# A change to a kernel

A Trainium2 kernel in raw Bass. Each change is traced through the code before it is run; then its result is given, and at the end why.

## The inputs

From the reference program:

~~~python
kernel_name = 'mk_macaron_d1_jaxref_r4_628b62'
_drawn_inputs = setup_inputs
def setup_inputs(seed: int=0):
    np.random.seed(seed)
    _w = jnp.asarray
    def _L0_attn_setup():
        import jax, jax.numpy as jnp
        import numpy as np
        N_HEAD = 16
        EPS = 1e-05
        ROPE_BASE = 10000.0
        key = jax.random.key(seed)
        ks = jax.random.split(key, 6)
        B, T, C = (2, 512, 256)
        s = 0.02
        return {'x': jax.random.normal(ks[0], (B, T, C), dtype=jnp.float32), 'wq': jax.random.normal(ks[1], (C, C), dtype=jnp.float32) * s, 'wk': jax.random.normal(ks[2], (C, C), dtype=jnp.float32) * s, 'wv': jax.random.normal(ks[3], (C, C), dtype=jnp.float32) * s, 'wproj': jax.random.normal(ks[4], (C, C), dtype=jnp.float32) * s, 'g_rms': jnp.ones((C // N_HEAD,), dtype=jnp.float32)}
    _L0_attn_in = _L0_attn_setup()
    def _L0_ffn_setup():
        import jax, jax.numpy as jnp
        import numpy as np
        D_MODEL = 256
        EXPERT_DIM = 1024
        N_EXPERTS = 8
        CAP_FACTOR = 0.5
        key = jax.random.key(seed)
        ks = jax.random.split(key, 7)
        inp = {'input': jax.random.normal(ks[0], (4, 1024, D_MODEL), dtype=jnp.float32), 'w_switch': jax.random.normal(ks[1], (D_MODEL, N_EXPERTS), dtype=jnp.float32) * 0.02, 'b_switch': jnp.zeros((N_EXPERTS,), jnp.float32), 'w1': jax.random.normal(ks[2], (N_EXPERTS, D_MODEL, EXPERT_DIM), dtype=jnp.float32) * 0.02, 'b1': jnp.zeros((N_EXPERTS, EXPERT_DIM), jnp.float32), 'w2': jax.random.normal(ks[3], (N_EXPERTS, EXPERT_DIM, D_MODEL), dtype=jnp.float32) * 0.02, 'b2': jnp.zeros((N_EXPERTS, D_MODEL), jnp.float32)}
        return inp
    _L0_ffn_in = _L0_ffn_setup()
    _d = {'L0_attn_x': _L0_attn_in['x'], 'L0_attn_wq': _L0_attn_in['wq'], 'L0_attn_wk': _L0_attn_in['wk'], 'L0_attn_wv': _L0_attn_in['wv'], 'L0_attn_wproj': _L0_attn_in['wproj'], 'L0_attn_g_rms': _L0_attn_in['g_rms'], 'L0_ffn_w_switch': _L0_ffn_in['w_switch'], 'L0_ffn_b_switch': _L0_ffn_in['b_switch'], 'L0_ffn_w1': _L0_ffn_in['w1'], 'L0_ffn_b1': _L0_ffn_in['b1'], 'L0_ffn_w2': _L0_ffn_in['w2'], 'L0_ffn_b2': _L0_ffn_in['b2']}
    _x0 = _d['L0_attn_x']
    _d['L0_attn_x'] = jax.random.normal(jax.random.fold_in(jax.random.key(seed), 1), (8, 1024, 256), dtype=_x0.dtype)
    del _x0
    return _d
def setup_inputs(seed=0):
    import zlib
    import numpy as np
    out = dict(_drawn_inputs(seed))
    spreads = {'L0_attn_g_rms': (1.0, 0.6),
     'L0_ffn_b_switch': (0.0, 0.1),
     'L0_ffn_b1': (0.0, 0.1),
     'L0_ffn_b2': (0.0, 0.1)}
    factors = {'L0_attn_wq': 4.119, 'L0_attn_wk': 4.151, 'L0_attn_wv': 2.873}
    for name, (base, spread) in spreads.items():
        noise = np.random.default_rng([zlib.crc32(name.encode()), seed]).standard_normal(out[name].shape)
        drawn = base * np.exp(spread * noise) if base else spread * noise
        out[name] = jnp.asarray(drawn.astype(out[name].dtype))
    for name, factor in factors.items():
        out[name] = (out[name] * factor).astype(out[name].dtype)
    return out
~~~

## The kernel

This version passes the check below. Parts that the changes do not touch are left out, as marked.

~~~python
import numpy as np
import concourse.bass as bass
from concourse import mybir
from collections import namedtuple
from contextlib import ExitStack
F32 = mybir.dt.float32
F32R = mybir.dt.float32r
BF16 = mybir.dt.bfloat16
I32 = mybir.dt.int32
ALU = mybir.AluOpType
ACT = mybir.ActivationFunctionType
AX = mybir.AxisListType
D = 256
H = 16
HD = 16
SEQ = 1024
NE = 8
HID = 1024
EPS = 1e-5
PIECE_Q = (0, 0, 1)
PIECE_K = (0, 1, 0)
ROWS_S, ROWS_ST = 49, 51
ROW, SENT = 516, 260
XC, SCC, TKC, MUC, RSC = 256, 512, 513, 514, 515
RELU_DVE = (3, 6)
UNIT = 16
BATCH = 64
LAG = 20
LATE = 2
HEADS, HEADS_ALONE = (1, 3, 0, 2), (0, 1, 2, 3)
RECIP = 21
EARLY = 12
XT_AT = (9, 10, 11, 12)
QK_AT = (16, 18, 20, 22, 24, 26, 28, 30)
ROOT_AT = (24, 32)
VALUES_AT = (52, 54, 56, 57)
PIECES = ((29, 0, 0), (31, 0, 1), (37, 0, 2), (39, 0, 3), (41, 1, 0), (43, 1, 1), (45, 1, 2), (47, 1, 3))
PIECES_0 = ((40, 0, 0), (41, 0, 2), (42, 1, 0), (43, 1, 2), (0, 1, 1), (1, 1, 3), (2, 0, 1), (4, 0, 3))
BEGIN = {1: 4, 2: 55, **{b: BATCH * (b - 1) - EARLY for b in range(3, 8)}}
PROJ_AT = (32, 33, 34, 35, 36, 37, 38, 39)
Way = namedtuple("Way", "stats mean inverse bias normal transposes turned logits logits_out back shift exp softmax "
                        "onehot count counted slots own settle scatter")
FIRST = (
# ... lines 44 to 76 left out
FIRST_END = 242
LEAVE = 43
LATER = Way(stats=[LEAVE - 8 + i for i in range(8)], mean=LEAVE, inverse=LEAVE, bias=LEAVE,
            normal=[LEAVE + 1 + i for i in range(4)], transposes=[LEAVE + t for t in (3, 4, 6, 8)],
            turned=[LEAVE + t for t in (3, 4, 6, 8)], logits=LEAVE + 10, logits_out=LEAVE + 10, back=LEAVE + 11,
            shift=LEAVE + 12, exp=LEAVE + 13, softmax=LEAVE + 14, onehot=LEAVE + 16, count=LEAVE + 19,
            counted=LEAVE + 19, slots=LEAVE + 20, own=LEAVE + 18,
            settle=[LEAVE + 23 + i for i in range(4)], scatter=[LEAVE + 27 + i for i in range(8)])
LAST = LEAVE + 35
AGAIN = (1, 48, 30, 2, 22, 6, 9)
AGAIN_AT = {17: 7, 18: 7, 19: 7, 20: 5}
RING = (4, 5, 6)
V_BANK = 7
RING_ALONE = (4, 5, 6, 1, 2, 3)
PRE, POST = 6, 7
class Own:
    def __init__(self, sem):
        self.sem, self.n = sem, 0
    def out(self, inst):
        inst.then_inc(self.sem, 1)
        self.n += 1
    def wait(self, e):
        e.wait_ge(self.sem, self.n)
class Side:
    def __init__(self):
        self.live = []
    def begin(self, base, gen):
        at = next(gen, None)
        if at is not None:
            self.live.append([base, base + at, gen])
    def run(self, n):
        for s in self.live:
            while s[1] is not None and s[1] <= n:
                at = next(s[2], None)
                s[1] = None if at is None else s[0] + at
        self.live = [s for s in self.live if s[1] is not None]
def way_of(c, NB):
    return LATER if c >= NB else FIRST[c]
def values_at(b, g):
    return VALUES_AT[g] - (4 if b == 2 else 0) if b else BATCH - 5 + g
def pieces(b, first=0, count=8):
    table = PIECES if b else PIECES_0
    for k in range(first, first + count):
        at, hf, j = table[k]
        yield k, at, hf, j, sum(p[1] == hf for p in table[:k])
def prepare(side, n, b, pre_x, split, values=None):
    side.begin(n, pre_x(b))
    side.begin(n, split(b) if b else split(b, 0, 4))
    if values is not None:
        for g in range(4):
            side.begin(n, values(b, g))
def build_program(nc, NB, x_in, wqkv, wproj, gq, wsw, bsw, w1, b1, w2, b2, cst, out):
    T = NB * SEQ
    NT = T // 128
    CAP = T // (2 * NE)
    CT = CAP // 128
    SLOTS = NE * CAP
    NU = NB * 4
    NS = NU * UNIT
    buf_d = [nc.dram_tensor(f"buf{i}", (SLOTS, SENT), F32, kind="Internal").ap() for i in range(2)]
    x2_d = nc.dram_tensor("x2d", (T, D), F32, kind="Internal").ap()
    after_d = [x2_d, out]
    rs_d = [nc.dram_tensor(f"rs{i}", (4, SEQ), F32, kind="Internal").ap() for i in range(2)]
    qs_d = [nc.dram_tensor(f"qs{i}", (2, 2 * D, SEQ), F32, kind="Internal").ap() for i in range(2)]
    ctx = ExitStack()
    with ctx:
        def sb(name, shape, dt=F32):
            return ctx.enter_context(nc.sbuf_tensor(name, shape, dt))
        def sem(name):
            return ctx.enter_context(nc.semaphore(name))
        def sems(name, n):
            return [sem(f"{name}{i}") for i in range(n)]
        QX = sb("QX", [128, 8, ROW])
        XTH = sb("XTH", [128, 2, SEQ], F32R)
# ... lines 151 to 153 left out
        XTP = nc.alloc_sbuf_tensor_at("XTP", [128, 2, SEQ], F32, offset=xt_at)
        XTL = nc.alloc_sbuf_tensor_at("XTL", [128, 2, SEQ], F32R, offset=xt_at)
        LT = sb("LT", [128, 256])
        CST = sb("CST", [128, 256 + NT + 64 + 64 + 128])
        CC = CST[:, 0:128].rearrange("p (t d) -> p t d", t=8)
        SS_ = CST[:, 128:256].rearrange("p (t d) -> p t d", t=8)
        TOK = CST[:, 256:256 + NT]
        o = 256 + NT
        DESC = CST[:, o:o + 64].rearrange("p (t e) -> p t e", e=8)
        ECAP = CST[:, o + 64:o + 128].rearrange("p (t e) -> p t e", e=8)
        IDN = CST[:, o + 128:o + 256]
        TRI = sb("TRI", [128, 128], BF16)
        ONES = sb("ONES", [128, 128], BF16)
        NEGH = sb("NEGH", [128, 32])
        GQ = sb("GQ", [128, 2, 16])
        TA = sb("TA", [128, 8, 2, 16])
        TB = sb("TB", [128, 8, 2, 16])
        WQH = sb("WQH", [128, 2, 768], F32R)
# ... lines 172 to 174 left out
        WQKV = nc.alloc_sbuf_tensor_at("WQKV", [128, 2, 768], F32, offset=wq_at)
        WQL = nc.alloc_sbuf_tensor_at("WQL", [128, 2, 768], F32R, offset=wq_at)
        WP = sb("WP", [128, 2, D])
        WSW = sb("WSW", [128, 2, 32])
        BSW = sb("BSW", [128, NE])
        B1 = sb("B1", [128, NE, 8])
        ST6 = sb("ST6", [128, 3, 8, 6])
        MV = sb("MV", [128, 3, 8, 2])
        VE = sb("VE", [128, 3, 8])
        SM = [sb(f"SM{i}", [128, 11, 64]) for i in range(2)]
        OHB = sb("OHB", [128, 3, 8, 8], BF16)
        CB = sb("CB", [128, 8], BF16)
        CF = sb("CF", [128, 2, 8])
        IDX = sb("IDX", [128, 2, NT], I32)
        NMX = sb("NMX", [128, 2, 32])
        MT = sb("MT", [32, 2, 2, 128], F32R)
        MR = sb("MR", [32, 2, 128])
        RS = sb("RS", [128, 3, 8])
        NB_ = sb("NB", [128, 3, 8])
        AB = sb("AB", [128, 2, 2, 8])
        RQ = sb("RQ", [128, 2, 128])
        RY = sb("RY", [128, 2, 128])
        RT = sb("RT", [128, 2, 128])
        RC = sb("RC", [128, 2, 32])
# ... lines 199 to 203 left out
        def put(name, shape, dt=F32, here=None):
            off = at[0] if here is None else here
            n = int(np.prod(shape[1:])) * (2 if dt == BF16 else 4) // 4
            if here is None:
                at[0] += n
            assert off + n <= words, (name, off, n)
            return nc.alloc_sbuf_tensor_at(name, shape, dt, offset=arena_at + 4 * off)
        def put2(name, shape):
            here = at[0]
            return put(name, shape), put(name + "R", shape, F32R, here=here)
        QK = put("QK", [128, 3, 512])
        T3 = put("T3", [128, 512])
        SQ = put("SQ", [128, 512])
        qr_at = at[0]
        QR = put("QR", [128, 8, 512])
        PX = put("PX", [128, 8, 256], here=qr_at + 2048)
        HI = put("HI", [128, 2, 512], F32R)
        R1, LO = put2("R1", [128, 2, 512])
        V17 = [put(f"V17{i}", [128, 8, H, 17]) for i in range(2)]
        QF = [put(f"QF{i}", [128, 2048], F32R) for i in range(3)]
        KF = [put(f"KF{i}", [128, 2048], F32R) for i in range(3)]
        PB = [put(f"PB{i}", [128, 2048]) for i in range(3)]
        YU = put("YU", [128, 2, 512])
        YT = put("YT", [128, 2, 1024])
        SB = put("SB", [128, 1024])
# ... lines 229 to 233 left out
        ZW = 4 * SENT
        ZT = put("ZT", [128, ZW])
        TRIF = put("TRIF", [128, 128])
        ONESF = put("ONESF", [128, 128])
        nx_at = at[0]
        HL, HLR = put2("HL", [128, 8, CAP])
        HHR = put("HHR", [128, 8, CAP], F32R)
        BL, BLR = put2("BL", [128, 2, CAP])
        BHR = put("BHR", [128, 2, CAP], F32R)
        BUF = [put(f"BUF{i}", [128, CT, SENT]) for i in range(3)]
        XB = put("XB", [128, CT, D])
        YO = [put(f"YO{i}", [128, CT, D]) for i in range(2)]
        B2 = put("B2", [128, NE, D])
        SIX = put("SIX", [128, NE, CT], I32)
        at[0] = nx_at
        xbuf = [QX] + [put(f"NX{i}", [128, 8, ROW]) for i in range(4)]
        SM += [put("SM2", [128, 11, 64])]
        XTP2 = put("XTP2", [128, 2, SEQ])
        PS = ctx.enter_context(nc.psum_tensor("PS", [128, 8, 512], F32))
        ld_cst, ld_par, ld_gq, ld_big, ld_b2 = sem("ld_cst"), sem("ld_par"), sem("ld_gq"), sem("ld_big"), sem("ld_b2")
        ld_tri = sem("ld_tri")
        ld_x, ld_px, ld_qx = sems("ld_x", NB), sem("ld_px"), sem("ld_qx")
        ld_w, ld_buf = sems("ld_w", 2), sems("ld_buf", 3)
        zeroed = sems("zeroed", 2)
        scat, st_x, st_o, st_y = sems("scat", 8), sems("st_x", NB), sems("st_o", 4), sems("st_y", 2)
        st_q, ld_u, ld_m = sems("st_q", 2), sems("ld_u", 3), sems("ld_m", 3)
        set_z, set_up, set_act = sem("set_z"), sem("set_up"), sem("set_act")
        ln_dev, ln_x0 = sem("ln_dev"), sem("ln_x0")
        ln_ve, ln_rs, ln_xn = sem("ln_ve"), sem("ln_rs"), sem("ln_xn")
        pn_ve, pn_rs, pn_xn = sem("pn_ve"), sem("pn_rs"), sem("pn_xn")
        xtq_full, xtq_out, lg_full, lg_out = sem("xtq_full"), sem("xtq_out"), sem("lg_full"), sem("lg_out")
        lt_full, lt_out, set_w = sem("lt_full"), sem("lt_out"), sem("set_w")
        rt_sub, rt_exp, rt_oh, rt_cb, rt_idx = sem("rt_sub"), sem("rt_exp"), sem("rt_oh"), sem("rt_cb"), sem("rt_idx")
        rt_sc, rt_ab = sem("rt_sc"), sem("rt_ab")
        cum_full, cum_out, settled = sem("cum_full"), sem("cum_out"), sem("settled")
        xb_done, bt_full, bt_out, bt_hi, bt_lo = sem("xb_done"), sem("bt_full"), sem("bt_out"), sem("bt_hi"), sem("bt_lo")
        w1_hi, w1_lo, w2_hi, w2_lo = sem("w1_hi"), sem("w1_lo"), sem("w2_hi"), sem("w2_lo")
        l1_full, h_act, h_dve, h_hi, h_lo = sem("l1_full"), sem("h_act"), sem("h_dve"), sem("h_hi"), sem("h_lo")
        l2_full, yo_sum, yo_done = sem("l2_full"), sem("yo_sum"), sem("yo_done")
        xt_full, xt_raw, xt_lo, v_full, v_out = sem("xt_full"), sem("xt_raw"), sem("xt_lo"), sem("v_full"), sem("v_out")
        qk_full, qk_out, qk_sq, sq_sum, rq_root, rope_free, rope_out = (
            sem("qk_full"), sem("qk_out"), sem("qk_sq"), sem("sq_sum"), sem("rq_root"), sem("rope_free"), sems("rope_out", 2))
        sp_full, sp_raw, sp_lo = sem("sp_full"), sem("sp_raw"), sems("sp_lo", 2)
        s_full, s_max, e_full, e_out, pv_full, pv_out = (
            sem("s_full"), sem("s_max"), sem("e_full"), sem("e_out"), sem("pv_full"), sem("pv_out"))
        mt_full, mt_hi, mt_out = sem("mt_full"), sem("mt_hi"), sem("mt_out")
        wq_hi, wq_lo = sem("wq_hi"), sem("wq_lo")
        ld_y, ld_rc, y_rec, st_rc, ld_sb, y_mul = (
            sem("ld_y"), sem("ld_rc"), sem("y_rec"), sems("st_rc", 2), sem("ld_sb"), sem("y_mul"))
        pj_full, pj_out, res_out = sem("pj_full"), sem("pj_out"), sem("res_out")
        own_v, own_a = Own(sem("own_v")), Own(sem("own_a"))
        own_g = Own(sem("own_g"))
        place = {}
        def xtq_bank(c, g):
            return g if c < NB else place["xtq", 4 * c + g]
        def lg_bank(c):
            return 4 + c % 2 if c < NB else place["lg", c]
        def lt_bank(c):
            return 7 if c < NB else place["lt", c]
        def cum_bank(c):
            return 6 if c < NB else place["cum", c]
        def xtq(c, g):
            return (XTP2 if c < NB and c % 2 else XTP)[:, :, g * 256:(g + 1) * 256]
        def heads(j):
            return HEADS if j < NS - LAG else HEADS_ALONE
        def batch_x(c):
            return xbuf[c % 5] if c < NB else QX
        def h_evicted(X, c8):
            n = sum(i in RELU_DVE for i in range(c8 + 1))
            if c8 in RELU_DVE:
                return h_dve, len(RELU_DVE) * X + n
            return h_act, (8 - len(RELU_DVE)) * X + c8 + 1 - n
        def rows(dram, b):
            return dram[b * SEQ:(b + 1) * SEQ, :].rearrange("(t p) d -> p t d", p=128)
        zw = SLOTS * SENT // 128 // ZW
        def sync_program(e):
            def zero(i, z):
                e.dma_start(buf_d[i].rearrange("(p z r) d -> z p (r d)", p=128, z=zw)[z], ZT[:, :]).then_inc(zeroed[i], 16)
            def load_w(X):
                k, x = X % 2, X % NE
                if X >= 2:
                    e.wait_ge(l2_full, 4 * (X - 1))
                e.dma_start(W1[k][:, :, :], w1[x].rearrange("(c p) n -> p c n", p=128)).then_inc(ld_w[k], 16)
                e.dma_start(W2[k][:, :, :], w2[x].rearrange("(k p) n -> p k n", p=128)).then_inc(ld_w[k], 16)
            def load_buf(X):
                ph, x = divmod(X, NE)
                if x >= 3:
                    e.wait_ge(yo_done, 4 * (X - 2))
                e.dma_start(BUF[x % 3][:, :, :],
                            buf_d[ph][x * CAP:(x + 1) * CAP, :].rearrange("(c p) d -> p c d", p=128)
                            ).then_inc(ld_buf[x % 3], 16)
            def experts(ph):
                for i in range(8):
                    e.wait_ge(scat[i], 16 * NB * (ph + 1))
                if ph:
                    e.wait_ge(pv_out, 2 * NU)
                    e.wait_ge(pj_full, 8 * NB)
                for x in range(3):
                    load_buf(NE * ph + x)
                e.dma_start(B2[:, :, :], b2.partition_broadcast(128)).then_inc(ld_b2, 16)
                for x in range(NE):
                    X = NE * ph + x
                    if x + 2 < NE:
                        load_w(X + 2)
                    if x + 3 < NE:
                        load_buf(X + 3)
                    if ph == 0:
                        for z in range(x * zw // NE, (x + 1) * zw // NE):
                            zero(1, z)
            def store_x(c):
                e.wait_ge(settled, 8 * c + 8)
                e.dma_start(rows(after_d[c // NB], c % NB), batch_x(c)[:, :, 0:D]).then_inc(st_x[c] if c < NB else st_o[c % 4], 16)
            def load_px(b):
                if b:
                    e.wait_ge(sp_full, 8 * b if b > 1 else 6)
                e.dma_start(PX[:, :, :], rows(x2_d, b)).then_inc(ld_px, 16)
            def stores(b, first=0, count=8):
                for k, at, hf, j, m in pieces(b, first, count):
                    yield at + 3
                    e.wait_ge(sp_lo[hf], 4 * b + m + 1)
                    if b >= 2 and k == 0:
                        for u in range(4 * b - 8, 4 * b - 4):
                            e.wait_ge(ld_u[u % 3], 192 * (u // 3 + 1))
                    for pc, src in enumerate((HI, LO)):
                        e.dma_start(qs_d[b % 2][pc, j * 128:(j + 1) * 128, hf * 512:(hf + 1) * 512],
                                    src[:, k % 2, :].bitcast(F32)).then_inc(st_q[k % 2], 16)
# ... lines 360 to 376 left out
            def load_max(u):
                e.wait_ge(mt_out, u + 1)
                for pc in range(2):
                    for ab in range(2):
                        row = 64 * ab + ROWS_S + pc
                        e.dma_start(QF[u % 3][row:row + 1, :].bitcast(F32).rearrange("q (a n) -> q a n", n=128),
                                    MT[16 * ab:16 * ab + 16, u % 2, pc, :].bitcast(F32)).then_inc(ld_m[u % 3], 16)
# ... lines 384 to 399 left out
            def spread(u):
                q, half = divmod(u, 2)
                e.wait_ge(y_rec, u + 1)
                e.dma_start(rs_d[u % 2].rearrange("h (i x) -> (h i) x", x=32), RC[:, u % 2, :]).then_inc(st_rc[u % 2], 16)
                yield LAG + LATE + RECIP + 2
                e.wait_ge(st_rc[u % 2], 16 * (u // 2 + 1))
                if half == 0 and q:
                    e.wait_ge(y_mul, 2 * q)
                for h in range(4):
                    row = 64 * half + 16 * h
                    e.dma_start(SB[row:row + 16, :], rs_d[u % 2][h:h + 1, :].to_broadcast([16, SEQ])).then_inc(ld_sb, 16)
            def load_qx(b):
                if b:
                    e.wait_ge(st_o[(b - 1) % 4], 16 * ((b - 1) // 4 + 1))
                    for i in range(8):
                        e.wait_ge(scat[i], 16 * (NB + b))
                e.dma_start(QX[:, :, XC:XC + D], rows(x2_d, b)).then_inc(ld_qx, 16)
            def unit(u):
                if u + 1 < NU and u % 4 < 3:
                    yield 5
                    load_unit(u + 1)
                yield 18
                load_max(u)
                yield LAG + LATE + 16
                gather(u)
                yield LAG + LATE + RECIP + 1
                yield from spread(u)
            def before(b):
                yield -3
                load_px(b)
                yield from stores(b) if b else stores(b, 0, 4)
                if b == 0:
                    load_unit(0)
                else:
                    yield BATCH * (b - 1) + (52 if b > 1 else 57) - BEGIN[b]
                    load_unit(4 * b)
            def after(b):
                yield 16
                load_qx(b)
                yield LEAVE + 28
                store_x(NB + b)
            def load_x(c):
                e.dma_start(batch_x(c)[:, :, XC:XC + D], rows(x_in, c)).then_inc(ld_x[c], 16)
# ... lines 443 to 510 left out
        def tensor_program(e):
            busy = {}
            def take(bank):
                if bank in busy:
                    e.wait_ge(*busy[bank])
            def transposes(bank, blocks):
                for j, block in enumerate(blocks):
                    m = e.transpose(PS[:, bank, j * 128:(j + 1) * 128], block, IDN)
                return m
            ringed, banks = [0], list(RING)
            def ring(kind, i):
                bank = place[kind, i] = banks[ringed[0] % len(banks)]
                ringed[0] += 1
                return bank
# ... lines 525 to 537 left out
            def route(c):
# ... lines 539 to 572 left out
                m.then_inc(cum_full, 1)
                busy[bank] = (cum_out, c + 1)
            def experts(ph):
                def gathered(X):
                    for g in range(0, CT, 2):
                        bank = PRE + g // 2
                        e.wait_ge(xb_done, 4 * X + g + 2)
                        take(bank)
                        transposes(bank, [XB[:, g + i, c * 128:(c + 1) * 128] for c in range(2) for i in range(2)]
                                   ).then_inc(bt_full, 1)
                        busy[bank] = (bt_out, 2 * X + g // 2 + 1)
                for bank in range(8):
                    take(bank)
                for i in range(8):
                    e.wait_ge(scat[i], 16 * NB * (ph + 1))
                again(AGAIN[4])
                gathered(NE * ph)
                again(AGAIN[5])
                for x in range(NE):
                    X = NE * ph + x
                    k = x % 2
                    e.wait_ge(w1_lo, 4 * X + 4)
                    e.wait_ge(bt_lo, 2 * X + 2)
                    for c8 in range(8):
                        bank = c8 % 2
                        take(bank)
                        for c in range(2):
                            lo, hi = W1L[k][:, c, c8 * 128:(c8 + 1) * 128], W1H[:, c, c8 * 128:(c8 + 1) * 128]
                            e.matmul(PS[:, bank, 0:CAP], lo, BHR[:, c, :], start=(c == 0), stop=False)
                            e.matmul(PS[:, bank, 0:CAP], hi, BLR[:, c, :], start=False, stop=False)
                            m = e.matmul(PS[:, bank, 0:CAP], hi, BHR[:, c, :], start=False, stop=(c == 1))
                        m.then_inc(l1_full, 1)
                        busy[bank] = h_evicted(X, c8)
                    if x + 1 < NE:
                        gathered(X + 1)
# ... lines 608 to 639 left out
            def projected(y, t, lo, hi):
                for c in range(2):
                    for x, w in ((XTL, WQH), (XTH, WQL), (XTH, WQH)):
                        m = e.matmul(y, x[:, c, t * 128:(t + 1) * 128], w[:, c, lo:hi],
                                     start=(c == 0 and x is XTL), stop=(c == 1 and x is XTH and w is WQH))
                return m
            def split(b, first=0, count=8):
                for k, at, hf, j, m in pieces(b, first, count):
                    yield at
                    e.wait_ge(rope_out[hf], 4 * b + 4)
                    bank = ring("split", 8 * b + k)
                    take(bank)
                    transposes(bank, [QR[:, 4 * hf + i, j * 128:(j + 1) * 128] for i in range(4)]).then_inc(sp_full, 1)
                    busy[bank] = (sp_raw, 8 * b + k + 1)
            def values(b, g):
                yield values_at(b, g)
                e.wait_ge(xt_lo, 4 * b + g + 1)
                bank = ring("v", 4 * b + g)
                take(bank)
                for i in range(2):
                    m = projected(PS[:, bank, i * 256:(i + 1) * 256], 2 * g + i, 512, 768)
                m.then_inc(v_full, 1)
                busy[bank] = (v_out, 4 * b + g + 1)
            def post(b):
                for t in range(8):
                    yield PROJ_AT[t]
                    e.wait_ge(y_mul, 4 * b + 4)
                    bank = ring("pj", 8 * b + t)
                    take(bank)
                    for c in range(2):
                        m = e.matmul(PS[:, bank, 0:256], YT[:, c, t * 128:(t + 1) * 128], WP[:, c, :],
                                     start=(c == 0), stop=(c == 1))
                    m.then_inc(pj_full, 1)
                    busy[bank] = (pj_out, 8 * b + t + 1)
            def maxima(u):
                yield 16
                e.wait_ge(s_max, 32 * u + 32)
                bank = ring("mt", u)
                take(bank)
                e.transpose(PS[0:32, bank, 0:128], NMX[:, u % 2, :], IDN).then_inc(mt_full, 1)
                busy[bank] = (mt_hi, u + 1)
# ... lines 681 to 720 left out
            def again(times, bank=0):
                for i in range(times):
                    e.matmul(PS[:, bank, :], ONES[:, :], ONES[:, :].unsqueeze(1).to_broadcast([128, 4, 128]),
                             start=True, stop=True)
            def between():
                yield LAG + LATE
                e.wait_ge(pv_out, 2 * NU)
                again(AGAIN[1])
                yield PROJ_AT[7] + 1
                again(AGAIN[2])
                for g in range(4):
                    yield LATER.transposes[g] + 1
                    again(AGAIN[3])
# ... lines 734 to 795 left out
        def scalar_program(e):
            def normalized(xx, dev, k, rs, n, xn, when, count=8):
                src, dst = xx
                for i in range(count):
                    yield when[i // 2]
                    if i == 0:
                        e.wait_ge(rs, n + 1)
                    e.activation(dst(i), src(i), ACT.Identity, scale=dev(i), bias=NB_[:, k, i:i + 1]
                                 ).then_inc(xn, 1)
# ... lines 805 to 817 left out
            def turned(c):
                way = way_of(c, NB)
                for g in range(4):
                    yield way.turned[g]
                    e.wait_ge(xtq_full, 4 * c + g + 1)
                    if 2 <= c < NB and g == 0:
                        e.wait_ge(lg_full, c - 1)
                    e.copy(xtq(c, g), PS[:, xtq_bank(c, g), :].rearrange("p (a n) -> p a n", a=2)).then_inc(xtq_out, 1)
            def route(c):
                way = way_of(c, NB)
# ... lines 828 to 830 left out
                if c:
                    e.wait_ge(lt_full, c)
                e.copy(LT[:, :], PS[:, lg_bank(c), 0:256]).then_inc(lg_out, 1)
                yield way.exp
                e.wait_ge(rt_sub, c + 1)
                e.activation(SM[k][:, 2, :], SM[k][:, 1, :], ACT.Exp).then_inc(rt_exp, 1)
                yield way.counted
                e.wait_ge(cum_full, c + 1)
                e.copy(SM[k][:, 5, :], PS[:, cum_bank(c), 0:64]).then_inc(cum_out, 1)
            def split_w1(X):
                k = X % 2
                e.wait_ge(ld_w[k], 32 * (X // 2 + 1))
                if X:
                    e.wait_ge(l1_full, 8 * X)
                for n in range(4):
                    c, h = divmod(n, 2)
                    e.copy(W1H[:, c, h * 512:h * 512 + 512], W1[k][:, c, h * 512:h * 512 + 512]).then_inc(w1_hi, 1)
            def split_w2(X):
                k = X % 2
                e.wait_ge(ld_w[k], 32 * (X // 2 + 1))
                if X >= 2:
                    e.wait_ge(l2_full, 4 * (X - 1))
                for n in range(4):
                    e.copy(W2H[k][:, 2 * n:2 * n + 2, :], W2[k][:, 2 * n:2 * n + 2, :]).then_inc(w2_hi, 1)
            def experts(ph):
                def gathered(X):
                    if X:
                        e.wait_ge(l1_full, 8 * X)
                    for g in range(0, CT, 2):
                        cols = slice(g * 128, (g + 2) * 128)
                        e.wait_ge(bt_full, 2 * X + g // 2 + 1)
                        e.copy(BL[:, :, cols], PS[:, PRE + g // 2, :].rearrange("p (a n) -> p a n", a=2)
                               ).then_inc(bt_out, 1)
                        e.wait_ge(bt_out, 2 * X + g // 2 + 1)
                        e.copy(BHR[:, :, cols], BL[:, :, cols]).then_inc(bt_hi, 1)
                gathered(NE * ph)
                for x in range(NE):
                    X = NE * ph + x
                    if X:
                        e.wait_ge(l2_full, 4 * X)
                    for c8 in range(8):
                        e.wait_ge(l1_full, 8 * X + c8 + 1)
                        if c8 not in RELU_DVE:
                            e.activation(HL[:, c8, :], PS[:, c8 % 2, 0:CAP], ACT.Relu, bias=B1[:, x, c8:c8 + 1]
                                         ).then_inc(h_act, 1)
                        e.wait_ge(*h_evicted(X, c8))
                        e.copy(HHR[:, c8, :], HL[:, c8, :]).then_inc(h_hi, 1)
                    if x + 1 < NE:
                        gathered(X + 1)
                        split_w1(X + 1)
                        split_w2(X + 1)
            def pre_x(b):
                if b == 0:
                    yield from normalized([lambda i: PX[:, i, :]] * 2, lambda i: RS[:, 0, i:i + 1], 0, pn_rs, b, pn_xn, [6 + i for i in range(4)])
                for g in range(4):
                    yield XT_AT[g]
                    e.wait_ge(xt_full, 4 * b + g + 1)
                    src = PS[:, place["xt", 4 * b + g], :].rearrange("p (a n) -> p a n", a=2)
                    e.copy(XTH[:, :, g * 256:(g + 1) * 256], src)
                    e.copy(XTP[:, :, g * 256:(g + 1) * 256], src).then_inc(xt_raw, 1)
                for t in range(8):
                    yield QK_AT[t]
# ... lines 893 to 895 left out
                    if n >= 3:
                        e.wait_ge(rope_free, n - 2)
                    e.copy(QK[:, n % 3, :], PS[:, bank, :]).then_inc(qk_out, 1)
                    if n:
                        e.wait_ge(sq_sum, n)
                    e.activation(SQ[:, :], PS[:, bank, :], ACT.Square).then_inc(qk_sq, 1)
            def split(b, first=0, count=8):
                for k, at, hf, j, m in pieces(b, first, count):
                    n = 8 * b + k
                    yield at
                    e.wait_ge(sp_full, n + 1)
                    if n >= 2:
                        e.wait_ge(st_q[n % 2], 32 * (n // 2))
                    e.copy(HI[:, n % 2, :], PS[:, place["split", n], :])
                    e.copy(R1[:, n % 2, :], PS[:, place["split", n], :]).then_inc(sp_raw, 1)
            def values(b, g):
                yield values_at(b, g)
                e.wait_ge(v_full, 4 * b + g + 1)
                if g == 0:
                    e.wait_ge(set_up, 2)
                    if b >= 2:
                        e.wait_ge(pv_full, 64 * (b - 1))
                e.copy(V17[b % 2][:, 2 * g:2 * g + 2, :, 0:16],
                       PS[:, place["v", 4 * b + g], :].rearrange("p (t h d) -> p t h d", t=2, h=H)).then_inc(v_out, 1)
            def post(b):
                for t in range(8):
                    yield PROJ_AT[t]
                    e.wait_ge(pj_full, 8 * b + t + 1)
                    if t == 0 and b:
                        e.wait_ge(st_o[(b - 1) % 4], 16 * ((b - 1) // 4 + 1))
                    e.copy(QX[:, t, 0:D], PS[:, place["pj", 8 * b + t], 0:256]).then_inc(pj_out, 1)
            def maxima(u):
                yield 16
                e.wait_ge(mt_full, u + 1)
                if u >= 2:
                    e.wait_ge(ld_m[(u - 2) % 3], 64 * ((u - 2) // 3 + 1))
                e.copy(MT[:, u % 2, 0, :], PS[0:32, place["mt", u], 0:128])
                e.copy(MR[:, u % 2, :], PS[0:32, place["mt", u], 0:128]).then_inc(mt_hi, 1)
            def exponential(j, i):
                h, tile = heads(j)[i], 4 * j + i
                e.wait_ge(e_full, tile + 1)
                if j >= 3 and i == 0:
                    e.wait_ge(pv_full, j - 2)
                e.activation(PB[j % 3][:, h * 512:(h + 1) * 512], PS[:, place["e", tile], :], ACT.Exp
                             ).then_inc(e_out, 1)
            def weighed(j):
                u, r = divmod(j, UNIT)
                th, sbk = divmod(r, 8)
                if sbk == 7:
                    e.wait_ge(pv_full, j + 1)
                    if u:
                        e.wait_ge(ld_y, 64 * u)
                        e.wait_ge(ld_rc, 64 * u)
                    e.copy(YU[:, th, :], PS[:, V_BANK, :]).then_inc(pv_out, 1)
            e.wait_ge(set_z, 1)
            e.activation(LT[:, 0:1], ZT[:, 0:1], ACT.Exp)
# ... lines 952 to 963 left out
            e.wait_ge(ld_big, 48)
            e.copy(WQH[:, :, :], WQKV[:, :, :]).then_inc(wq_hi, 1)
            for k in range(NB):
                e.wait_ge(st_x[k], 16)
# ... lines 968 to 975 left out
            def ones():
                for k in range(3):
                    for t in (QF[k], KF[k]):
                        e.copy(t[32:64, :], ONES[32:64, 0:1].to_broadcast([32, 2048]))
                        e.copy(t[96:128, :], ONES[96:128, 0:1].to_broadcast([32, 2048])).then_inc(set_act, 1)
                    yield BATCH - 1
            side.begin(0, ones())
# ... lines 983 to 1019 left out
        def vector_program(e):
# ... lines 1021 to 1036 left out
            def route(c):
# ... lines 1038 to 1040 left out
                def here(i):
                    if c < NB:
                        if i == 0:
                            e.wait_ge(ld_x[c], 16)
                            if c >= 3:
                                e.wait_ge(ln_dev, c - 2)
                    elif i % 2 == 0:
                        e.wait_ge(res_out, 4 * b + i // 2 + 1)
                src = lambda i: xx[:, i, XC:XC + D]
                yield from moments(c % 3 if c < NB else 1, src, way.stats, way.mean, here, ln_ve, xx[:, :, MUC])
                if c < NB:
# ... lines 1052 to 1056 left out
                    if c == 0:
                        for i in range(4, 8):
                            e.tensor_scalar(xx[:, i, 0:D], src(i), MV[:, k3, i, 0:1], xx[:, i, RSC:RSC + 1],
                                            ALU.subtract, ALU.mult).then_inc(ln_x0, 1)
                v = lambda j: SM[k][:, j, :].rearrange("p (t e) -> p t e", e=8)
                s8 = lambda j: SM[k][:, 9, j * 8:j * 8 + 8]
# ... lines 1063 to 1073 left out
                own.wait(e)
                e.tensor_tensor(v(1), v(0), bc(s8(0)), ALU.subtract).then_inc(rt_sub, 1)
                yield way.softmax
                e.wait_ge(rt_exp, c + 1)
# ... lines 1078 to 1144 left out
            def split_w1(X):
                k = X % 2
                for n in range(4):
                    c, h = divmod(n, 2)
                    part = slice(h * 512, h * 512 + 512)
                    e.wait_ge(w1_hi, 4 * X + n + 1)
                    e.tensor_tensor(W1L[k][:, c, part], W1[k][:, c, part], W1H[:, c, part].bitcast(F32), ALU.subtract
                                    ).then_inc(w1_lo, 1)
            def split_w2(X):
                k = X % 2
                for n in range(4):
                    part = slice(2 * n, 2 * n + 2)
                    e.wait_ge(w2_hi, 4 * X + n + 1)
                    e.tensor_tensor(W2L[k][:, part, :], W2[k][:, part, :], W2H[k][:, part, :].bitcast(F32),
                                    ALU.subtract).then_inc(w2_lo, 1)
            def experts(ph):
                def gathered(X):
                    for g in range(0, CT, 2):
                        cols = slice(g * 128, (g + 2) * 128)
                        e.wait_ge(bt_hi, 2 * X + g // 2 + 1)
                        e.tensor_tensor(BLR[:, :, cols], BL[:, :, cols], BHR[:, :, cols].bitcast(F32), ALU.subtract
                                        ).then_inc(bt_lo, 1)
                e.wait_ge(ld_buf[0], 16 * (3 * ph + 1))
                for g in range(CT):
                    e.tensor_scalar(XB[:, g, :], BUF[0][:, g, 0:D], BUF[0][:, g, MUC - XC:MUC - XC + 1],
                                    BUF[0][:, g, RSC - XC:RSC - XC + 1], ALU.subtract, ALU.mult).then_inc(xb_done, 1)
                gathered(NE * ph)
                for x in range(NE):
                    X = NE * ph + x
                    k, q = x % 2, x % 3
                    for c8 in range(8):
                        if c8 in RELU_DVE:
                            e.wait_ge(l1_full, 8 * X + c8 + 1)
                            e.tensor_scalar(HL[:, c8, :], PS[:, c8 % 2, 0:CAP], B1[:, x, c8:c8 + 1], 0.0,
                                            ALU.add, ALU.max).then_inc(h_dve, 1)
                        e.wait_ge(h_hi, 8 * X + c8 + 1)
                        e.tensor_tensor(HLR[:, c8, :], HL[:, c8, :], HHR[:, c8, :].bitcast(F32), ALU.subtract
                                        ).then_inc(h_lo, 1)
                    if x + 1 < NE:
                        gathered(X + 1)
                        split_w1(X + 1)
                        split_w2(X + 1)
                    e.wait_ge(ld_buf[q], 16 * ((3, 3, 2)[q] * ph + x // 3 + 1))
                    own.out(e.tensor_scalar(SIX[:, x, :], BUF[q][:, :, TKC - XC], -1.0, float(T), ALU.mult, ALU.add))
                    if x == 0:
                        e.wait_ge(ld_b2, 16 * (ph + 1))
                    if X >= 2:
                        e.wait_ge(st_y[k], 64 * (X // 2))
                    for s in range(CT):
                        e.wait_ge(l2_full, 4 * X + s + 1)
                        e.tensor_tensor(YO[k][:, s, :], PS[:, 2 + s, 0:D], B2[:, x, :], ALU.add).then_inc(yo_sum, 1)
                    for s in range(CT):
                        e.wait_ge(yo_sum, 4 * X + s + 1)
                        e.scalar_tensor_tensor(YO[k][:, s, :], YO[k][:, s, :], BUF[q][:, s, SCC - XC:SCC - XC + 1],
                                               BUF[q][:, s, 0:D], ALU.mult, ALU.add).then_inc(yo_done, 1)
            def pre_x(b):
                def here(i):
                    if i == 0:
                        e.wait_ge(ld_px, 16 * (b + 1))
# ... lines 1204 to 1222 left out
            def split(b, first=0, count=8):
                for k, at, hf, j, m in pieces(b, first, count):
                    if k < 4 and b == 0:
                        yield at + 1
                        e.wait_ge(sp_raw, 8 * b + k + 1)
                        e.tensor_tensor(LO[:, k % 2, :], R1[:, k % 2, :], HI[:, k % 2, :].bitcast(F32), ALU.subtract
                                        ).then_inc(sp_lo[hf], 1)
            def maxima(u):
                p = u % 2
                yield UNIT + 1
                e.wait_ge(mt_hi, u + 1)
                e.tensor_tensor(MT[:, p, 1, :], MR[:, p, :], MT[:, p, 0, :].bitcast(F32), ALU.subtract
                                ).then_inc(mt_out, 1)
            def sums(u):
                yield LAG + LATE + RECIP
                e.wait_ge(ld_rc, 64 * (u + 1))
                e.reciprocal(RC[:, u % 2, :], RC[:, u % 2, :]).then_inc(y_rec, 1)
            def maximum(n, i):
                u, r = divmod(n, UNIT)
                tile = 2 * n + i
                e.wait_ge(s_full, tile + 1)
                at = 16 * i + r
                e.tensor_reduce(NMX[:, u % 2, at:at + 1], PS[:, 2 * i:2 * i + 2, :], AX.XY, ALU.max, negate=True
                                ).then_inc(s_max, 1)
# ... lines 1247 to 1328 left out
        def scale(e, n):
            t = n % 8
            hf, kk = divmod(t, 4)
            e.tensor_tensor(g32(QR[:, t, :]), g32(QR[:, t, :]),
                            RY[:, hf, 32 * kk:32 * kk + 32].unsqueeze(2).to_broadcast([128, 32, 16]), ALU.mult
                            ).then_inc(rope_out[hf], 1)
        def gpsimd_program(e):
            own = own_g
            def inverse(k, ve, rs, n, dev=None):
                e.wait_ge(ve, n + 1)
                own.out(e.tensor_tensor(RS[:, k, :], VE[:, k, :], NEGH[:, 0:8], ALU.pow))
                own.wait(e)
                if dev is not None:
                    e.tensor_copy(dev, RS[:, k, :])
                own.out(e.tensor_tensor(NB_[:, k, :], MV[:, k, :, 0], RS[:, k, :], ALU.mult))
                own.wait(e)
                e.tensor_scalar(NB_[:, k, :], NB_[:, k, :], -1.0, None, ALU.mult).then_inc(rs, 1)
            def scatter(c):
# ... lines 1347 to 1352 left out
                for i in range(8):
                    yield way.scatter[i]
                    if c:
                        e.wait_ge(scat[i], 16 * c)
                    e.indirect_dma_start(
                        out=buf_d[ph], out_offset=bass.IndirectOffsetOnAxis(ap=IDX[:, ph, b * 8 + i:b * 8 + i + 1], axis=0),
                        in_=xx[:, i, XC:ROW], in_offset=None, bounds_check=SLOTS - 1, oob_is_err=False
                        ).then_inc(scat[i], 16)
            def experts(ph):
                def normalized(X):
                    x = X % NE
                    q = x % 3
                    e.wait_ge(ld_buf[q], 16 * ((3, 3, 2)[q] * ph + x // 3 + 1))
                    e.wait_ge(bt_full, 2 * X)
                    for g in range(CT):
                        e.tensor_scalar(XB[:, g, :], BUF[q][:, g, 0:D], BUF[q][:, g, MUC - XC:MUC - XC + 1],
                                        BUF[q][:, g, RSC - XC:RSC - XC + 1], ALU.subtract, ALU.mult).then_inc(xb_done, 1)
                normalized(NE * ph + 1)
                for k in range(4 if ph else NB):
                    e.wait_ge(*((st_o[k], 16 * NB // 4) if ph else (st_x[k], 16)))
                for x in range(NE):
                    X = NE * ph + x
                    k = x % 2
                    if x + 2 < NE:
                        normalized(X + 2)
                    for s in range(CT):
                        e.wait_ge(yo_done, 4 * X + s + 1)
                        e.indirect_dma_start(
# ... lines 1381 to 1402 left out
            def normalized(src, dst, k, xn):
                for i in range(8):
                    e.tensor_scalar(dst(i), src(i), RS[:, k, i:i + 1], NB_[:, k, i:i + 1], ALU.mult, ALU.add
                                    ).then_inc(xn, 1)
# ... lines 1407 to 1434 left out
            def split(b, first=0, count=8):
                for k, at, hf, j, m in pieces(b, first, count):
                    if b or k >= 4:
                        yield at + 1
                        e.wait_ge(sp_raw, 8 * b + k + 1)
                        e.tensor_tensor(LO[:, k % 2, :], R1[:, k % 2, :], HI[:, k % 2, :].bitcast(F32), ALU.subtract
                                        ).then_inc(sp_lo[hf], 1)
            def post(b):
                for g in range(4):
                    yield PROJ_AT[2 * g + 1] + 1
                    e.wait_ge(pj_out, 8 * b + 2 * g + 2)
                    e.wait_ge(ld_qx, 16 * (b + 1))
                    e.tensor_tensor(QX[:, 2 * g:2 * g + 2, XC:XC + D], QX[:, 2 * g:2 * g + 2, 0:D],
                                    QX[:, 2 * g:2 * g + 2, XC:XC + D], ALU.add).then_inc(res_out, 1)
            def sums(u):
                q, half = divmod(u, 2)
                if half:
                    yield LAG + LATE + RECIP + 4
                    e.wait_ge(ld_sb, 64 * (u + 1))
                    e.wait_ge(ld_y, 64 * (u + 1))
                    for th in range(2):
                        part = slice(th * 512, th * 512 + 512)
                        e.tensor_tensor(YT[:, q % 2, part], YT[:, q % 2, part], SB[:, part], ALU.mult).then_inc(y_mul, 1)
# ... lines 1458 to 1484 left out
            e.wait_ge(wq_hi, 1)
            e.tensor_tensor(WQL[:, :, :], WQKV[:, :, :], WQH[:, :, :].bitcast(F32), ALU.subtract).then_inc(wq_lo, 1)
            experts(0)
            prepare(side, 0, 0, pre_x, split)
# ... lines 1489 to 1511 left out
def shape_constants(NB):
    T = NB * SEQ
    NT = T // 128
    inv = (1.0 / np.float32(10000.0) ** (np.arange(0, HD, 2, dtype=np.float32) / np.float32(HD))).astype(np.float32)
    fr = np.outer(np.arange(SEQ, dtype=np.float32), inv).astype(np.float32)
    def bf16(a):
        w = np.ascontiguousarray(a.astype(np.float32)).view(np.uint32)
        w = (w + 0x7FFF + ((w >> 16) & 1)) & np.uint32(0xFFFF0000)
        return w.view(np.float32)
# ... lines 1521 to 1526 left out
    desc = np.tile(8 - e, (128, 8))
    ecap = np.tile(e * cap, (128, 8))
# ... lines 1529 to 1547 left out
def kernel(**inputs):
    import concourse.bacc as _bacc
    from concourse.bass_utils import run_bass_kernel_spmd as _run
    a = {k: np.asarray(v) for k, v in inputs.items()}
    shape = a["L0_attn_x"].shape
    arrays = laid_out(a)
    nc = _bacc.Bacc("TRN2", target_bir_lowering=False, num_devices=1)
    aps = [nc.dram_tensor(k, v.shape, F32, kind="ExternalInput").ap() for k, v in arrays.items()]
    out = nc.dram_tensor("out_x", (shape[0] * SEQ, D), F32, kind="ExternalOutput").ap()
    build_program(nc, shape[0], *aps, out)
    r = _run(nc, [arrays], core_ids=[0])
    return r.results[0]["out_x"].reshape(shape)
~~~

## The check

Each version is built for the chip and then run in the instruction-level simulator with its race detector on. The run must end, and the outputs must be finite and agree with the reference within bounds. A version can fail by a data race, a semaphore race, a deadlock, NaN or inf, wrong values, a read of memory that it has not written, or a refusal by the build. The simulator fills memory that was never written with NaN and refuses most reads of bytes that still belong to an earlier tile. The race detector takes semaphore waits and drains, with what follows from them, as order. Queue order serves between TensorE's matmuls and transposes, except in the row-tile case below; on another engine it does not order a compute instruction's write after an earlier compute instruction's read, whatever the distance. It also counts as data races, when nothing orders them, two engines on one PSUM bank and 32-partition quadrant, reads included; two matmuls from different row tiles of one tiling mode into one bank and quadrant; and two Pool instructions in which different Q7 cores both read or both write the same 16 partitions, the cores being counted from each operand's start partition. A wait on an engine's compute instruction covers its earlier compute instructions. Most reads of SBUF or PSUM bytes last written under another tensor's name are refused, padding included.

## Change 1, to the kernel above

~~~diff
--- before.py
+++ after.py
@@ -83,7 +83,7 @@
             counted=LEAVE + 19, slots=LEAVE + 20, own=LEAVE + 18,
             settle=[LEAVE + 23 + i for i in range(4)], scatter=[LEAVE + 27 + i for i in range(8)])
 LAST = LEAVE + 35
-AGAIN = (1, 48, 30, 2, 22, 6, 9)
+AGAIN = (1, 48, 30, 2, 14, 3, 9)
 AGAIN_AT = {17: 7, 18: 7, 19: 7, 20: 5}
 RING = (4, 5, 6)
 V_BANK = 7
@@ -253,7 +253,7 @@
         ld_cst, ld_par, ld_gq, ld_big, ld_b2 = sem("ld_cst"), sem("ld_par"), sem("ld_gq"), sem("ld_big"), sem("ld_b2")
         ld_tri = sem("ld_tri")
         ld_x, ld_px, ld_qx = sems("ld_x", NB), sem("ld_px"), sem("ld_qx")
-        ld_w, ld_buf = sems("ld_w", 2), sems("ld_buf", 3)
+        ld_w, ld_buf, ld_first = sems("ld_w", 2), sems("ld_buf", 3), sems("ld_first", CT)
         zeroed = sems("zeroed", 2)
         scat, st_x, st_o, st_y = sems("scat", 8), sems("st_x", NB), sems("st_o", 4), sems("st_y", 2)
         st_q, ld_u, ld_m = sems("st_q", 2), sems("ld_u", 3), sems("ld_m", 3)
@@ -303,6 +303,10 @@
             if c8 in RELU_DVE:
                 return h_dve, len(RELU_DVE) * X + n
             return h_act, (8 - len(RELU_DVE)) * X + c8 + 1 - n
+        def buf_in(x, ph):
+            return 16 * ((2, 3, 2)[x % 3] * ph + x // 3 + (1 if x % 3 else 0))
+        def copied(X, g):
+            return 2 * X + g // 2 - 1 - 2 * (X // NE)
         def rows(dram, b):
             return dram[b * SEQ:(b + 1) * SEQ, :].rearrange("(t p) d -> p t d", p=128)
         zw = SLOTS * SENT // 128 // ZW
@@ -328,7 +332,11 @@
                 if ph:
                     e.wait_ge(pv_out, 2 * NU)
                     e.wait_ge(pj_full, 8 * NB)
-                for x in range(3):
+                for g in range(CT):
+                    e.dma_start(BUF[0][:, g, :], buf_d[ph][g * 128:(g + 1) * 128, :]).then_inc(ld_first[g], 16)
+                for g in range(CT):
+                    e.wait_ge(ld_first[g], 16 * (ph + 1))
+                for x in range(1, 3):
                     load_buf(NE * ph + x)
                 e.dma_start(B2[:, :, :], b2.partition_broadcast(128)).then_inc(ld_b2, 16)
                 for x in range(NE):
@@ -580,7 +588,7 @@
                         take(bank)
                         transposes(bank, [XB[:, g + i, c * 128:(c + 1) * 128] for c in range(2) for i in range(2)]
                                    ).then_inc(bt_full, 1)
-                        busy[bank] = (bt_out, 2 * X + g // 2 + 1)
+                        busy[bank] = (bt_out, copied(X, g)) if X % NE else (bt_lo, 2 * X + g // 2 + 1)
                 for bank in range(8):
                     take(bank)
                 for i in range(8):
@@ -861,9 +869,12 @@
                         e.wait_ge(bt_full, 2 * X + g // 2 + 1)
                         e.copy(BL[:, :, cols], PS[:, PRE + g // 2, :].rearrange("p (a n) -> p a n", a=2)
                                ).then_inc(bt_out, 1)
-                        e.wait_ge(bt_out, 2 * X + g // 2 + 1)
+                        e.wait_ge(bt_out, copied(X, g))
                         e.copy(BHR[:, :, cols], BL[:, :, cols]).then_inc(bt_hi, 1)
-                gathered(NE * ph)
+                for g in range(0, CT, 2):
+                    e.wait_ge(bt_full, 2 * NE * ph + g // 2 + 1)
+                    e.copy(BHR[:, :, g * 128:(g + 2) * 128], PS[:, PRE + g // 2, :].rearrange("p (a n) -> p a n", a=2)
+                           ).then_inc(bt_hi, 1)
                 for x in range(NE):
                     X = NE * ph + x
                     if X:
@@ -1164,11 +1175,15 @@
                         e.wait_ge(bt_hi, 2 * X + g // 2 + 1)
                         e.tensor_tensor(BLR[:, :, cols], BL[:, :, cols], BHR[:, :, cols].bitcast(F32), ALU.subtract
                                         ).then_inc(bt_lo, 1)
-                e.wait_ge(ld_buf[0], 16 * (3 * ph + 1))
                 for g in range(CT):
+                    e.wait_ge(ld_first[g], 16 * (ph + 1))
                     e.tensor_scalar(XB[:, g, :], BUF[0][:, g, 0:D], BUF[0][:, g, MUC - XC:MUC - XC + 1],
                                     BUF[0][:, g, RSC - XC:RSC - XC + 1], ALU.subtract, ALU.mult).then_inc(xb_done, 1)
-                gathered(NE * ph)
+                for g in range(0, CT, 2):
+                    cols = slice(g * 128, (g + 2) * 128)
+                    e.wait_ge(bt_hi, 2 * NE * ph + g // 2 + 1)
+                    e.tensor_tensor(BLR[:, :, cols], PS[:, PRE + g // 2, :].rearrange("p (a n) -> p a n", a=2),
+                                    BHR[:, :, cols].bitcast(F32), ALU.subtract).then_inc(bt_lo, 1)
                 for x in range(NE):
                     X = NE * ph + x
                     k, q = x % 2, x % 3
@@ -1184,7 +1199,8 @@
                         gathered(X + 1)
                         split_w1(X + 1)
                         split_w2(X + 1)
-                    e.wait_ge(ld_buf[q], 16 * ((3, 3, 2)[q] * ph + x // 3 + 1))
+                    if x:
+                        e.wait_ge(ld_buf[q], buf_in(x, ph))
                     own.out(e.tensor_scalar(SIX[:, x, :], BUF[q][:, :, TKC - XC], -1.0, float(T), ALU.mult, ALU.add))
                     if x == 0:
                         e.wait_ge(ld_b2, 16 * (ph + 1))
@@ -1362,7 +1378,7 @@
                 def normalized(X):
                     x = X % NE
                     q = x % 3
-                    e.wait_ge(ld_buf[q], 16 * ((3, 3, 2)[q] * ph + x // 3 + 1))
+                    e.wait_ge(ld_buf[q], buf_in(x, ph))
                     e.wait_ge(bt_full, 2 * X)
                     for g in range(CT):
                         e.tensor_scalar(XB[:, g, :], BUF[q][:, g, 0:D], BUF[q][:, g, MUC - XC:MUC - XC + 1],
~~~

### Trace

1. Hunks in order.
- `AGAIN[4]` 22 to 14, `AGAIN[5]` 6 to 3: fewer filler matmuls into bank 0.
- New semaphores `ld_first`, CT of them.
- Helpers `buf_in` (counts on `ld_buf`) and `copied` (counts on `bt_out`).
- Sync: the first `BUF[0]` load of a phase becomes CT DMAs on `ld_first[g]`, waited for by Sync; `load_buf` runs for x = 1, 2.
- Tensor: `busy[bank]` for banks 6, 7 uses `copied`, or `bt_lo` when X % 8 == 0.
- Scalar: `bt_out` wait uses `copied`; the first expert copies PSUM straight into `BHR`, without `BL` or `bt_out`.
- Vector: waits on `ld_first[g]`; first `BLR` is formed from PSUM; `ld_buf` wait uses `buf_in` and is skipped at x = 0.
- GpSimd: `ld_buf` wait uses `buf_in`.

2. Constants. NB = 8, T = 8192, CAP = 512, CT = 4. `PRE = 6`, so g = 0, 2 use banks 6, 7. X is 0..7 in phase 0 and 8..15 in phase 1. Four more semaphores: the printed list comes to roughly 140.

3. Are the `ld_buf` counts right? Loads per phase: slot 0 gets x = 3, 6; slot 1 gets x = 1, 4, 7; slot 2 gets x = 2, 5. That is (2, 3, 2).
- Phase 0: `buf_in` gives x=1: 16, x=2: 16, x=3: 16·(0+1+0) = 16, x=4: 32, x=5: 32, x=6: 32, x=7: 48.
- Phase 1: x=1: 16·(3+0+1) = 64, x=2: 48, x=3: 16·(2+1) = 48, x=6: 64, x=7: 16·(3+2+1) = 96.
Each equals the ordinal of that load on its slot. GpSimd `normalized` is called for x = 1 and x + 2 < 8, so `buf_in(0, ph)` is never used there. Can two loads be in flight on one slot semaphore? `load_buf` with x >= 3 waits `yo_done >= 4 * (X - 2)`, which follows Vector's wait on the earlier load of that slot. Closed.

4. Does the split load move the same bytes? The old view `(c p) d -> p c d` puts row c·128 + p at `BUF[0][p, c]`; the new DMA puts rows g·128.. into `BUF[0][:, g, :]`, shape [128, 260] on both sides, for expert 0 (rows 0..511). Same data. Each `ld_first[g]` gets one DMA per phase: 16, then 32, as waited for. Sync's wait on its own DMAs depends on nothing else and cannot hang. The phase-1 overwrite of `BUF[0]` stands behind the same unchanged waits (`scat`, `pv_out`, `pj_full`) at the same position.

5. Vector at x = 0 drops the `ld_buf` wait. Its reads of `BUF[0]` for `SIX` and `YO` come after the loop that waited on all four `ld_first[g]`. Covered by those waits.

6. Are the `bt_out` counts right? Increments now come only from X = 1..7 and 9..15, two each.
- X=1: `copied` = 2+0−1 = 1, then 2. First and second increments.
- X=7: 13, 14. Phase 0 ends at 14.
- X=9: 18−1−2 = 15, then 16. X=15: 30−1−2 = 27, 28.
All match. `bt_full`, `bt_hi`, `bt_lo` still get two increments per X: Scalar waits `bt_full` 1, 2 (17, 18 in phase 1), Vector waits `bt_hi` likewise. If left-out lines use `bt_out`, they are not visible and are not guessed at.

7. Banks 6 and 7 now have two readers for the first expert. Do they collide? The Trainium skill, page "PSUM — Partial Sum Buffer", states that two engines on one bank and quadrant collide even when both read. Bank 6: Scalar reads and increments `bt_hi` to 1; Vector waits `bt_hi >= 1` and then reads. Bank 7: `bt_hi >= 2` likewise. Vector on bank 6 beside Scalar or TensorE on bank 7 is a different bank. TensorE reuses bank 6 in `gathered(1)` through `take`, now `(bt_lo, 1)`, and bank 7 with `(bt_lo, 2)`; `bt_lo` follows both readers, and `e.wait_ge(bt_lo, 2 * X + 2)` already passed. In `experts` the filler `again` uses bank 0 only.

8. Operand legality. Scalar copies PSUM into an F32R tile, SBUF output, 4-byte elements, shape [128, 2, 256] on both sides. Vector's `tensor_tensor` has one PSUM input and one SBUF input, within the one-PSUM-input limit. `BHR` is written under its name before Vector's `bitcast` read, ordered by `bt_hi`.

9. Values. Old: BL = PS, BHR = round(BL), BLR = BL − BHR. New: BHR = round(PS), BLR = PS − BHR. An fp32 copy is exact, so the results agree.

10. Names sharing bytes: `BL, BLR = put2(...)`. For the first expert `BLR` is written by Vector and read by TensorE as `BLR`. For X = 1, Scalar writes `BL` after `l1_full >= 8`, so after TensorE's reads of `BLR` and, through `bt_lo`, after Vector's write. Vector then reads `BL`, last written as `BL`. No read crosses names.

11. Waits lost with the removed Scalar call `gathered(NE * ph)`: `l1_full >= 8 * X` (only for X = 8, value 64) and the own wait on `bt_out`. The second guarded the read of `BL`, which no longer exists. The first guarded the write of `BHR` against expert 7's matmuls that read it. Is that still ordered? In `experts(0)` at x = 7, c8 = 7, Scalar executes `e.wait_ge(l1_full, 8 * X + c8 + 1)` = 64 already. The removed wait was redundant.

12. The write of `BHR` at X = 8 against Vector's last read of it in `gathered(7)`: that read increments `bt_lo` to 16, TensorE waits on it, the matmuls raise `l1_full` to 64, Scalar waited. Vector's write of `BLR` at X = 8 follows `bt_hi` 17, hence Scalar's `l1_full` wait, hence TensorE's reads. Against attention tensors that may share the arena (layout lines left out): Scalar's write follows `bt_full`, `xb_done`, `ld_first`, and Sync's `pv_out` and `pj_full` waits; the chain keeps its shape with `ld_first[0], [1]` in place of `ld_buf[0]`.

13. `XB`: GpSimd `normalized(1)` waits `bt_full >= 2`, after the transposes that read all four `XB` blocks. `xb_done` increments 1..4 come from Vector before any from GpSimd, since `bt_full >= 2` needs `xb_done >= 4`. Unchanged in order.

14. Deadlock? Vector: `XB` g = 0..3, then `bt_hi`. TensorE needs `xb_done` 2 and 4, both issued ahead of that wait. Scalar needs only `bt_full`. Sync's later loads only start after four local DMAs land. The cycle does not form.

15. Semaphore ambiguity on `bt_hi`: the new copies are on Scalar, the same single producer, in queue order with the `gathered` copies; `bt_lo` stays with Vector alone.

16. Weighing. All recomputed counts match their increments, and the removed waits are covered. The riskiest new access is Vector's read of banks 6 and 7 next to Scalar's read and TensorE's next write; it is closed by `e.wait_ge(bt_hi, 2 * NE * ph + g // 2 + 1)` and by `busy[bank] = (bt_lo, 2 * X + g // 2 + 1)`. The remaining doubt lies in left-out lines such as TensorE's second expert layer. The version is expected to pass.

Verdict before the run: it passes the check (chance of passing: 90 in 100).

### Result

The version passed the check. It also gave the right result on a Trainium2 chip.

## Why change 1 passed

A near version failed with a data race:

~~~text
PsumBankConflict: PSUM bank conflict (core 0): Activation READ(PS) and the earlier DVE READ(PS) both use PSUM bank 6, partitions 0-31, and nothing orders them: the earlier instruction is DVE instruction #425 and engine Activation is only synchronized with DVE instructions through #422.
Prior Instruction I-23616 : DVE TensorCopy wait:S[bt_full]>=1 out=[dt.float32@BL_92_set:[[1024, 128], [512, 2], [1, 256]]] in=[dt.float32@PS_set+3072:[[4096, 128], [1, 512]]]  update:S[bt_out]++1
Current Instruction I-15990 : ACT TensorCopy wait:S[bt_full]>=1 out=[dt.float32r@BHR_94_set:[[1024, 128], [512, 2], [1, 256]]] in=[dt.float32@PS_set+3072:[[4096, 128], [1, 512]]]  update:S[bt_hi]++1
~~~

From that version to this one:

~~~diff
--- before.py
+++ after.py
@@ -306,4 +306,6 @@
         def buf_in(x, ph):
             return 16 * ((2, 3, 2)[x % 3] * ph + x // 3 + (1 if x % 3 else 0))
+        def copied(X, g):
+            return 2 * X + g // 2 - 1 - 2 * (X // NE)
         def rows(dram, b):
             return dram[b * SEQ:(b + 1) * SEQ, :].rearrange("(t p) d -> p t d", p=128)
@@ -587,5 +589,5 @@
                         transposes(bank, [XB[:, g + i, c * 128:(c + 1) * 128] for c in range(2) for i in range(2)]
                                    ).then_inc(bt_full, 1)
-                        busy[bank] = (bt_out, 2 * X + g // 2 + 1)
+                        busy[bank] = (bt_out, copied(X, g)) if X % NE else (bt_lo, 2 * X + g // 2 + 1)
                 for bank in range(8):
                     take(bank)
@@ -868,5 +870,5 @@
                         e.copy(BL[:, :, cols], PS[:, PRE + g // 2, :].rearrange("p (a n) -> p a n", a=2)
                                ).then_inc(bt_out, 1)
-                        e.wait_ge(bt_out, 2 * X + g // 2 + 1)
+                        e.wait_ge(bt_out, copied(X, g))
                         e.copy(BHR[:, :, cols], BL[:, :, cols]).then_inc(bt_hi, 1)
                 for g in range(0, CT, 2):
@@ -1180,12 +1182,7 @@
                 for g in range(0, CT, 2):
                     cols = slice(g * 128, (g + 2) * 128)
-                    n = 2 * NE * ph + g // 2 + 1
-                    e.wait_ge(bt_full, n)
-                    e.tensor_copy(BL[:, :, cols], PS[:, PRE + g // 2, :].rearrange("p (a n) -> p a n", a=2)
-                                  ).then_inc(bt_out, 1)
-                    e.wait_ge(bt_out, n)
-                    e.wait_ge(bt_hi, n)
-                    e.tensor_tensor(BLR[:, :, cols], BL[:, :, cols], BHR[:, :, cols].bitcast(F32), ALU.subtract
-                                    ).then_inc(bt_lo, 1)
+                    e.wait_ge(bt_hi, 2 * NE * ph + g // 2 + 1)
+                    e.tensor_tensor(BLR[:, :, cols], PS[:, PRE + g // 2, :].rearrange("p (a n) -> p a n", a=2),
+                                    BHR[:, :, cols].bitcast(F32), ALU.subtract).then_inc(bt_lo, 1)
                 for x in range(NE):
                     X = NE * ph + x
~~~

The exposed place is the first expert of each phase, where PSUM banks 6 and 7 gain a second reader: Scalar copies the bank into `BHR`, and Vector reads it to form `BLR`. The deciding rule is in the Trainium skill, page "PSUM — Partial Sum Buffer": two engines on one bank and quadrant collide even when both only read. The message applies the same rule.

`e.wait_ge(bt_hi, 2 * NE * ph + g // 2 + 1)` keeps it right. Scalar's copy increments `bt_hi`, so Vector reads bank 6 at 1 and bank 7 at 2 (17 and 18 in phase 1), after Scalar has finished.

In the near version Vector's `tensor_copy` into `BL` waited only on `e.wait_ge(bt_full, n)`; its `bt_hi` wait stood after that copy. The message names this pair: I-23616 (DVE, out `BL`) and I-15990 (ACT, out `BHR`), both with `wait:S[bt_full]>=1`, both reading `PS_set+3072`, which is 6 × 512, bank 6. Two consumers of one signal are not ordered with each other.

Before the change, the copy into `BL` on Scalar was the only reader of these banks at that point, and `BHR` was copied from SBUF. The near version on a chip: not run.

The trace in hindsight. Step 7 decided it: it posed the read-against-read collision on banks 6 and 7 and closed it with the `bt_hi` wait, the order the near version lacked. The counts of steps 3 and 6 recompute as written; the semaphores of step 2 come to 143. Step 3 closed the in-flight question only for x >= 3; the phase 1 loads at x = 1, 2 were not traced. Steps 4, 6 and 12 rested on left-out lines (code between phases, other uses of `bt_out`, arena layout). The pass, and the right result on the chip, settle those doubts and that of step 16 for these inputs.

To carry over. When a change gives a PSUM bank and quadrant a second reader on another engine, check that semaphore waits or drains, with what follows from them, put one reader's completion before the other's read; a shared wait on the TensorE producer's semaphore does not by itself order the two.
